# A change to a kernel

A Trainium2 kernel in raw Bass. Each change is traced through the code before it is run; then its result is given, and at the end why.

## The inputs

The reference program's inputs, by name, type and shape:

~~~text
x: float32 [8, 256, 256]
ctx_1024: float32 [8, 256, 256]
mask_BxS2_bk0: bool [8, 256]
L0_xattn_sa_wq: float32 [256, 1024]
L0_xattn_sa_wk: float32 [256, 1024]
L0_xattn_sa_wv: float32 [256, 1024]
L0_xattn_sa_wo: float32 [1024, 256]
L0_xattn_sa_bo: float32 [256]
L0_xattn_ca_wq: float32 [256, 1024]
L0_xattn_ca_wk: float32 [256, 1024]
L0_xattn_ca_wv: float32 [256, 1024]
L0_xattn_ca_wo: float32 [1024, 256]
L0_xattn_ca_bo: float32 [256]
L0_xattn_ln1_g: float32 [256]
L0_xattn_ln1_b: float32 [256]
L0_xattn_ln2_g: float32 [256]
L0_xattn_ln2_b: float32 [256]
L0_xattn_ln3_g: float32 [256]
L0_xattn_ln3_b: float32 [256]
L0_xattn_fc1_w: float32 [256, 1024]
L0_xattn_fc1_b: float32 [1024]
L0_xattn_fc2_w: float32 [1024, 256]
L0_xattn_fc2_b: float32 [256]
L0_ffn_w1s: float32 [256, 1024]
L0_ffn_w2s: float32 [256, 1024]
L0_ffn_w3s: float32 [1024, 256]
L0_ffn_W1: float32 [8, 256, 1024]
L0_ffn_W2: float32 [8, 256, 1024]
L0_ffn_W3: float32 [8, 1024, 256]
L0_ffn_Wg: float32 [256, 8]
~~~

## The kernel

This version passes the check below. Parts that the changes do not touch are left out, as marked.

~~~python
from contextlib import ExitStack
import concourse.bass as bass
from concourse import mybir
F32 = mybir.dt.float32
F32R = mybir.dt.float32r
BF16 = mybir.dt.bfloat16
I32 = mybir.dt.int32
U8 = mybir.dt.uint8
ACT = mybir.ActivationFunctionType
ALU = mybir.AluOpType
AX = mybir.AxisListType
P = 128
B, S, D = 8, 256, 256
T = B * S
H, DH = 16, 64
INNER = H * DH
FF = 1024
E = 8
KC = D // P
ST = S // P
PAIRS = H // 2
GROUPS = 4
HG = H // GROUPS
FC = FF // P
EPS = 1e-5
SCALE = DH ** -0.5
MASKED = -(2.0 ** 126)
LOWEST = -3.0e38
SLOT = 256
SLOTS = T // SLOT + E - 1
TT = T // P
class Links:
    def __init__(self, eng, sem, per_turn=0, turn=0, before=0):
        self.eng, self.sem, self.per_turn, self.turn, self.before, self.n = eng, sem, per_turn, turn, before, 0
    def mark(self, ins):
        ins.then_inc(self.sem, 1)
        self.n += 1
    def join(self):
        self.eng.wait_ge(self.sem, self.turn * self.per_turn + (self.before + self.n))
    def __call__(self, ins):
        self.mark(ins)
        self.join()
    def close(self):
        assert self.n == self.per_turn, (self.n, self.per_turn)
def product(pe, out, stationary, moving, start, stop):
    (wh, wl), (mh, ml) = stationary, moving
    pe.matmul(out, wl, mh, start=start, stop=False, skip_group_check=True)
    pe.matmul(out, wh, ml, start=False, stop=False, skip_group_check=True)
    return pe.matmul(out, wh, mh, start=False, stop=stop, skip_group_check=True)
def make_identity(pool, ident, sem):
    pool.memset(ident, 0.0).then_inc(sem, 1)
    pool.wait_ge(sem, 1)
    pool.affine_select(out=ident, in_=ident, compare_op=ALU.not_equal, fill=1.0, base=0,
                       pattern=[[-1, P]], channel_multiplier=1).then_inc(sem, 1)
def layer_norm(dve, link, gate, x, out, work, squares, stat, veps_ready, rstd_ready, rstd_at, g=None, beta=None):
    n = x.shape[1]
    total, nmean, ssq, veps, rstd = (stat[:, k, 0:n] for k in range(5))
    link(dve.tensor_reduce(total, x, AX.X, ALU.add))
    link(dve.tensor_scalar(nmean, total, -1.0 / D, None, ALU.mult))
    for t in range(n):
        link.mark(dve.tensor_scalar(work[:, t, :], x[:, t, :], nmean[:, t:t + 1], None, ALU.add))
    for t in range(n):
        link.join()
        dve.sem_inc(gate, 1)
        link.mark(dve.tensor_tensor_reduce(squares[:, t, :], work[:, t, :], work[:, t, :], 1.0, 0.0,
                                           ALU.mult, ALU.add, ssq[:, t:t + 1]))
    link.join()
    dve.tensor_scalar(veps, ssq, 1.0 / D, EPS, ALU.mult, ALU.add).then_inc(veps_ready, 1)
    dve.wait_ge(rstd_ready, rstd_at)
    for t in range(n):
        if g is None:
            link.mark(dve.tensor_scalar(out[:, t, :], work[:, t, :], rstd[:, t:t + 1], None, ALU.mult))
        else:
            link.mark(dve.scalar_tensor_tensor(out=out[:, t, :], in0=work[:, t, :],
                                               scalar=rstd[:, t:t + 1], in1=g, op0=ALU.mult, op1=ALU.mult))
# ... lines 76 to 80 left out
def norm_links(n, affine):
    return 2 + 3 * n + (n if affine else 0)
def load_weights(nc, weights, prefix):
    PIECE = 2048
    with ExitStack() as ctx:
# ... lines 86 to 90 left out
        for w, (hi, lo) in weights:
            k, n = w.shape
            step = PIECE // n
            for c in range(0, k // P, step):
                pieces.append((w.rearrange("(c p) n -> p c n", p=P)[:, c:c + step, :], n,
                               hi[:, c * n:(c + step) * n], lo[:, c * n:(c + step) * n]))
        with nc.Block() as block:
            @block.sync
            def _(sp):
                for i, (src, n, _, _) in enumerate(pieces):
                    if i >= 3:
                        sp.wait_ge(lo_ready, i - 2)
                    sp.dma_start(raw[i % 3][:, :].rearrange("p (c n) -> p c n", n=n), src).then_inc(landed[i % 3], 16)
            @block.scalar
            def _(act):
                for i, (_, _, hi, _) in enumerate(pieces):
                    act.wait_ge(landed[i % 3], 16 * (i // 3 + 1))
                    act.activation(hi, raw[i % 3][:, :], ACT.Copy).then_inc(hi_ready, 1)
            @block.vector
            def _(dve):
                for i, (_, _, hi, lo) in enumerate(pieces):
                    dve.wait_ge(hi_ready, i + 1)
                    dve.tensor_tensor(lo, raw[i % 3][:, :], hi.bitcast(F32), ALU.subtract).then_inc(lo_ready, 1)
def attention(nc, name, cross, x_rows, ctx_rows, mask, wq, wk, wv, wo, bo, g, beta, out_rows):
    with ExitStack() as ctx:
        def sb(n, shape, dt=F32):
            return ctx.enter_context(nc.sbuf_tensor(f"{name}_{n}", shape, dt))
        def psum(n):
            return ctx.enter_context(nc.psum_tensor(f"{name}_{n}", [P, 512], F32))
        def sem(n):
            return ctx.enter_context(nc.semaphore(f"{name}_{n}"))
        def split(n, shape):
            return sb(n + "_hi", shape, F32R), sb(n + "_lo", shape, F32R)
        WQ, WK, WV, WO = (split(n, [P, KC * INNER]) for n in ("wq", "wk", "wv", "wo"))
        load_weights(nc, list(zip((wq, wk, wv, wo), (WQ, WK, WV, WO))), name)
        def wpart(W, c, a, b):
            return tuple(w[:, c * INNER + a:c * INNER + b] for w in W)
        NSRC = 2 if cross else 1
        xin = [sb(f"xin{i}", [P, ST, D]) for i in range(NSRC)]
        qrow = sb("qrow", [P, ST, D]) if not cross else xin[0]
        resid = sb("resid", [P, ST, D])
        XT = [split(f"xt{i}", [P, KC, S]) for i in range(NSRC)]
        QT, KVT = XT[0], XT[-1]
        VP = split("vpad", [P, 2, ST, HG, P])
        QK = split("qk", [P, 2, 2, S])
        SM = sb("scores", [P, 2, ST, S])
        PR = sb("probs", [P, 2, ST, S])
        PT = split("probs_t", [P, 2, ST, S])
        OT = split("heads_t", [P, PAIRS, S])
        y, ywork, yout = sb("y", [P, ST, D]), sb("ywork", [P, ST, D]), sb("yout", [P, ST, D])
        mask8, maskf = sb("mask8", [P, T], U8), sb("maskf", [P, S])
        bo_b, g_b, beta_b = sb("bo_b", [P, D]), sb("g_b", [P, D]), sb("beta_b", [P, D])
        ident = sb("ident", [P, P])
        mx, nb, sums, inv = (sb(n, [P, 2, ST]) for n in ("mx", "nb", "sums", "inv"))
        stat, statx = sb("stat", [P, 5, ST]), sb("statx", [P, 5, ST])
        mhalf = sb("mhalf", [P, ST])
        ps_pj = [psum(f"ps_pj{i}") for i in range(2)]
        ps_s = [psum(f"ps_s{i}") for i in range(2)]
        ps_t = [psum(f"ps_t{i}") for i in range(2)]
        ps_pv, ps_aux = psum("ps_pv"), psum("ps_aux")
        const_in, id_ready, pad_ready, half_ready = sem("const_in"), sem("id_ready"), sem("pad_ready"), sem("half_ready")
        x_in = [sem(f"x_in{i}") for i in range(NSRC)]
        y_stored, y_ready = sem("y_stored"), sem("y_ready")
        resid_ready, qrow_ready = sem("resid_ready"), sem("qrow_ready")
        tr_done, tr_hi, tr_lo = sem("tr_done"), sem("tr_hi"), sem("tr_lo")
        pj_done, pj_hi, pj_lo = sem("pj_done"), sem("pj_hi"), sem("pj_lo")
        s_done, max_ready, exp_ready, norm_ready = sem("s_done"), sem("max_ready"), sem("exp_ready"), sem("norm_ready")
        inv_ready, norm2_ready = sem("inv_ready"), sem("norm2_ready")
        t_done, t_hi, t_lo = sem("t_done"), sem("t_hi"), sem("t_lo")
        pv_done, o_hi, o_lo = sem("pv_done"), sem("o_hi"), sem("o_lo")
        out_done, out_used = sem("out_done"), sem("out_used")
        veps_ready, rstd_ready = sem("veps_ready"), sem("rstd_ready")
# ... lines 163 to 178 stand in the diff
            for dst, src in ((bo_b, bo), (g_b, g), (beta_b, beta)):
                sp.dma_start(dst[:, :], src.partition_broadcast(P)).then_inc(const_in, 16)
            sp.dma_start(mask8[:, :], mask.rearrange("b s -> (b s)").partition_broadcast(P)).then_inc(const_in, 16)
        @block.gpsimd
        def _(pool):
            make_identity(pool, ident[:, :], id_ready)
            pool.memset(mhalf[:, :], -0.5).then_inc(half_ready, 1)
# ... lines 186 to 411 stand in the diff
                    for t in range(ST):
                        for odd in range(2):
                            last = dve.tensor_tensor(vpad_half(VP[1], k, t, odd), v_half(ps_pj[m % 2], t, odd),
                                                     vpad_half(VP[0], k, t, odd).bitcast(F32), ALU.subtract)
                else:
                    last = dve.tensor_tensor(QK[1][:, k % 2, :, :].rearrange("p a s -> p (a s)"), ps_pj[m % 2][:, :],
# ... lines 418 to 441 stand in the diff
                    last = dve.tensor_scalar(PR[:, n % 2, t, :], PR[:, n % 2, t, :], inv[:, n % 2, t:t + 1], None, ALU.mult)
                last.then_inc(norm2_ready, 1)
            def lo_of_probs(b, n):
                dve.wait_ge(t_hi, H * b + n + 1)
                dve.tensor_tensor(PT[1][:, n % 2, :, :].rearrange("p a s -> p (a s)"), ps_t[n % 2][:, :],
                                  PT[0][:, n % 2, :, :].rearrange("p a s -> p (a s)").bitcast(F32),
                                  ALU.subtract).then_inc(t_lo, 1)
            def lo_of_pair(b, pair):
                dve.wait_ge(o_hi, PAIRS * b + pair + 1)
                dve.tensor_tensor(OT[1][:, pair, :], ps_pv[:, 0:S], OT[0][:, pair, :].bitcast(F32),
                                  ALU.subtract).then_inc(o_lo, 1)
            def residual_sum(link, b):
                dve.wait_ge(out_done, b + 1)
                dve.wait_ge(resid_ready, ST * (b + 1))
                link(dve.tensor_tensor(y[:, :, :].rearrange("p t d -> p (t d)"), ps_aux[:, :],
                                       resid[:, :, :].rearrange("p t d -> p (t d)"), ALU.add))
                dve.sem_inc(out_used, 1)
            def output_norm(link, b):
# ... lines 460 to 498 stand in the diff
        partial_rows, slot_rows):
    NT, N, BLOCKS = 4, 512, T // 512
    with ExitStack() as ctx:
        def sb(n, shape, dt=F32):
            return ctx.enter_context(nc.sbuf_tensor(f"{name}_{n}", shape, dt))
        def psum(n):
            return ctx.enter_context(nc.psum_tensor(f"{name}_{n}", [P, 512], F32))
        def sem(n):
            return ctx.enter_context(nc.semaphore(f"{name}_{n}"))
        def split(n, shape):
            return sb(n + "_hi", shape, F32R), sb(n + "_lo", shape, F32R)
        FC1, FC2, W1, W2, W3 = (split(n, [P, 2048]) for n in ("fc1", "fc2", "w1", "w2", "w3"))
        load_weights(nc, list(zip((fc1, fc2, w1s, w2s, w3s), (FC1, FC2, W1, W2, W3))), name)
        WG, wg_raw = split("wg", [P, KC * E]), sb("wg_raw", [P, KC, E])
        hin, xin = sb("hin", [P, NT, D]), sb("xin", [P, NT, D])
        XT = split("xt", [P, KC, N])
        GT = split("gt", [P, FC, N])
        G, A = sb("g", [P, 2, N]), sb("a", [P, 2, N])
        y, ywork, ynorm, squares = (sb(n, [P, NT, D]) for n in ("y", "ywork", "ynorm", "squares"))
        x2, xn2, part = (sb(n, [P, NT, D]) for n in ("x2", "xn2", "part"))
        b1, b2_b, g_b, beta_b = sb("b1", [P, FC]), sb("b2_b", [P, D]), sb("g_b", [P, D]), sb("beta_b", [P, D])
        ident, zeros, stat, mhalf = sb("ident", [P, P]), sb("zeros", [P, 768]), sb("stat", [P, 5, NT]), sb("mhalf", [P, NT])
        ps_u, ps_v, ps_d = ([psum(f"ps_{k}{i}") for i in range(2)] for k in "uvd")
        ps_l = psum("ps_l")
        const_in, wg_in, id_ready, half_ready = sem("const_in"), sem("wg_in"), sem("id_ready"), sem("half_ready")
        zero_ready, zeroed = sem("zero_ready"), sem("zeroed")
        h_in, x_in, rows_used = sem("h_in"), sem("x_in"), sem("rows_used")
        xn2_ready, part_ready, xn2_stored, part_stored = sem("xn2_ready"), sem("part_ready"), sem("xn2_stored"), sem("part_stored")
        tr_done, tr_hi, tr_lo = sem("tr_done"), sem("tr_hi"), sem("tr_lo")
        up_done, gelu_ready, act_lo = sem("up_done"), sem("gelu_ready"), sem("act_lo")
        down_done, logits_done, wg_ready = sem("down_done"), sem("logits_done"), sem("wg_ready")
        veps_ready, rstd_ready = sem("veps_ready"), sem("rstd_ready")
        dve_links, dve_gate, pool_gate = sem("dve_links"), sem("dve_gate"), sem("pool_gate")
        block = ctx.enter_context(nc.Block())
        @block.sync
        def _(sp):
            for dst, src in ((b2_b, fc2_b), (g_b, g), (beta_b, beta)):
                sp.dma_start(dst[:, :], src.partition_broadcast(P)).then_inc(const_in, 16)
            with nc.allow_non_contiguous_dma(reason="1024 biases, once"):
                sp.dma_start(b1[:, :], fc1_b.rearrange("(m p) -> p m", p=P)).then_inc(const_in, 16)
# ... lines 539 to 545 left out
        def _(pool):
            make_identity(pool, ident[:, :], id_ready)
# ... lines 548 to 550 left out
            def load(t):
                pool.dma_start(hin[:, :, :], h_rows(t)).then_inc(h_in, 16)
                pool.dma_start(xin[:, :, :], x_rows(t)).then_inc(x_in, 16)
            load(0)
            with pool.Fori(0, BLOCKS) as t:
                for k in range(2):
                    pool.wait_ge(veps_ready, 2 * t + k + 1)
                    pool.tensor_tensor(stat[:, 4, :], stat[:, 3, :], mhalf[:, :], ALU.pow).then_inc(rstd_ready, 1)
                    if k == 0:
                        pool.wait_ge(rows_used, t + 1)
                        pool.sem_inc(pool_gate, 1)
                        load(pool.snap((t + 1) % BLOCKS))
                pool.wait_ge(xn2_ready, t + 1)
                pool.sem_inc(pool_gate, 1)
                pool.dma_start(normed_rows(t), xn2[:, :, :]).then_inc(xn2_stored, 16)
                pool.wait_ge(part_ready, t + 2)
                pool.sem_inc(pool_gate, 1)
                pool.dma_start(partial_rows(t), part[:, :, :]).then_inc(part_stored, 16)
                pool.wait_ge(xn2_stored, 16 * (t + 1))
                pool.sem_inc(pool_gate, 1)
                pool.wait_ge(part_stored, 16 * (t + 1))
                pool.sem_inc(pool_gate, 1)
            pool.wait_ge(h_in, 16 * (BLOCKS + 1))
            pool.wait_ge(x_in, 16 * (BLOCKS + 1))
        @block.tensor
        def _(pe):
            pe.wait_ge(id_ready, 2)
            pe.wait_ge(wg_ready, 2)
            with pe.Fori(0, BLOCKS) as t:
                for k, (src, ups, down) in enumerate(((hin, ((FC1, ps_u),), FC2), (xn2, ((W1, ps_u), (W2, ps_v)), W3))):
# ... lines 581 to 585 left out
                    for c in range(KC):
                        for i in range(NT):
                            last = pe.transpose(ps_d[c][:, i * P:(i + 1) * P], src[:, i, c * P:(c + 1) * P], ident[:, :])
                        last.then_inc(tr_done, 1)
                    pe.wait_ge(tr_lo, 2 * KC * t + KC * (k + 1))
                    if k:
                        for i in range(NT):
                            for c in range(KC):
                                last = product(pe, ps_l[:, i * E:(i + 1) * E], tuple(w[:, c, i * P:(i + 1) * P] for w in XT),
                                               tuple(w[:, c * E:(c + 1) * E] for w in WG), c == 0 and i == 0, c == KC - 1)
                        last.then_inc(logits_done, 1)
                    for m in range(FC):
                        if m >= 2:
                            pe.wait_ge(act_lo, 2 * FC * t + FC * k + m - 1)
                        for W, bank in ups:
                            for c in range(KC):
                                last = product(pe, bank[m % 2][:, :], tuple(w[:, c * FF + m * P:c * FF + (m + 1) * P] for w in W),
                                               tuple(w[:, c, :] for w in XT), c == 0, c == KC - 1)
                        last.then_inc(up_done, 1)
                    for m in range(FC):
                        pe.wait_ge(act_lo, 2 * FC * t + FC * k + m + 1)
                        for i in range(NT):
                            last = product(pe, ps_d[i // 2][:, (i % 2) * D:(i % 2 + 1) * D],
                                           tuple(w[:, m, i * P:(i + 1) * P] for w in GT),
                                           tuple(w[:, m * D:(m + 1) * D] for w in down), m == 0 and i % 2 == 0, m == FC - 1)
                    last.then_inc(down_done, 1)
        @block.scalar
        def _(act):
            act.wait_ge(const_in, 64)
            act.wait_ge(wg_in, 16)
            act.activation(WG[0][:, :], wg_raw[:, :, :].rearrange("p c e -> p (c e)"), ACT.Copy).then_inc(wg_ready, 1)
            with act.Fori(0, BLOCKS) as t:
                for k in range(2):
                    for c in range(KC):
                        act.wait_ge(tr_done, 2 * KC * t + KC * k + c + 1)
                        act.activation(XT[0][:, c, :], ps_d[c][:, :], ACT.Copy).then_inc(tr_hi, 1)
                    for m in range(FC):
# ... lines 623 to 625 left out
                        act.activation(G[:, m % 2, :], ps_u[m % 2][:, :], ACT.Gelu,
                                       bias=b1[:, m:m + 1] if k == 0 else 0.0).then_inc(gelu_ready, 1)
        @block.vector
        def _(dve):
            per_turn = FC + 2 + NT + norm_links(NT, True) + 1 + norm_links(NT, False) + 2 * FC + 1 + 2
# ... lines 631 to 633 left out
            dve.wait_ge(const_in, 64)
            dve.sem_inc(part_ready, 1)
            with dve.Fori(0, BLOCKS) as t:
                link = Links(dve, dve_links, per_turn, t)
                for k in range(2):
                    for c in range(KC):
# ... lines 640 to 676 left out
def route(nc, logits, position, slot_expert, normed, slot_rows):
    with ExitStack() as ctx:
        def sb(n, shape, dt=F32):
            return ctx.enter_context(nc.sbuf_tensor(f"route_{n}", shape, dt))
        def sem(n):
            return ctx.enter_context(nc.semaphore(f"route_{n}"))
        rows = sb("rows", [P, TT, D])
        expert_no, slot_no, step_no = sb("expert_no", [P, TT, E]), sb("slot_no", [P, SLOTS, E]), sb("step_no", [P, E, T // SLOT])
        before, ones = sb("before", [P, P], BF16), sb("ones", [P, P], BF16)
        top, key, first = sb("top", [P, TT]), sb("key", [P, TT, E]), sb("first", [P, TT])
# ... lines 687 to 691 left out
        rows_in, consts, pool_links, dve_links = sem("rows_in"), sem("consts"), sem("pool_links"), sem("dve_links")
# ... lines 693 to 755 left out
def experts(nc, slot_expert, w1, w2, w3, slot_rows, slot_out):
    with ExitStack() as ctx:
        def sb(n, shape, dt=F32):
            return ctx.enter_context(nc.sbuf_tensor(f"moe_{n}", shape, dt))
# ... lines 760 to 766 left out
        xin, yout, ident = sb("xin", [P, NT, D]), sb("yout", [P, NT, D]), sb("ident", [P, P])
# ... lines 768 to 770 left out
        ps_u, ps_v, ps_d, ps_t = [psum(f"u{i}") for i in range(2)], [psum(f"v{i}") for i in range(2)], psum("d"), psum("t")
        raw_in = [sem(f"raw_in{i}") for i in range(3)]
        w_hi, w_lo = [sem(f"w_hi{i}") for i in range(3)], [sem(f"w_lo{i}") for i in range(3)]
        id_ready, x_in, tr_done, tr_hi, tr_lo = sem("id_ready"), sem("x_in"), sem("tr_done"), sem("tr_hi"), sem("tr_lo")
        up_done, gelu_ready, act_lo, down_done = sem("up_done"), sem("gelu_ready"), sem("act_lo"), sem("down_done")
        y_ready, y_stored, dve_links = sem("y_ready"), sem("y_stored"), sem("dve_links")
        sp_gate, pool_gate, yout_free = sem("sp_gate"), sem("pool_gate"), sem("yout_free")
# ... lines 778 to 782 left out
            def load(slot):
                e = sp.value_load(slot_expert[0:1, bass.ds(slot, 1)], min_val=0, max_val=E - 1)
                for k in range(3):
                    n = srcs[k].shape[3]
                    sp.dma_start(raw[:, k, :].rearrange("p (o c n) -> p o c n", o=1, n=n), srcs[k][:, bass.ds(e, 1), :, :])\
                        .then_inc(raw_in[k], 16)
# ... lines 789 to 797 left out
            def load(s):
                pool.dma_start(xin[:, :, :], slot_rows[bass.ds(s * SLOT, SLOT), :].rearrange("(t p) d -> p t d", p=P))\
                    .then_inc(x_in, 16)
# ... lines 801 to 803 left out
            def store(s):
                pool.wait_ge(y_ready, s + 2)
                pool.sem_inc(pool_gate, 1)
                pool.dma_start(slot_out[bass.ds(s * SLOT, SLOT), :].rearrange("(t p) d -> p t d", p=P), yout[:, :, :])\
                    .then_inc(y_stored, 16)
# ... lines 809 to 830 left out
            def transposes(at):
                pe.wait_ge(x_in, 16 * at)
                for c in range(KC):
                    for t in range(NT):
                        last = pe.transpose(ps_t[:, c * SLOT + t * P:c * SLOT + (t + 1) * P], xin[:, t, c * P:(c + 1) * P], ident[:, :])
                last.then_inc(tr_done, 1)
# ... lines 837 to 865 left out
            def hi_of_transposes(at):
                act.wait_ge(tr_done, at)
                act.activation(XT[0][:, :, :].rearrange("p c s -> p (c s)"), ps_t[:, :], ACT.Copy).then_inc(tr_hi, 1)
# ... lines 869 to 893 left out
            def lo_of_transposes(at):
                dve.wait_ge(tr_hi, at)
                dve.tensor_tensor(XT[1][:, :, :].rearrange("p c s -> p (c s)"), ps_t[:, :],
                                  XT[0][:, :, :].rearrange("p c s -> p (c s)").bitcast(F32), ALU.subtract).then_inc(tr_lo, 1)
# ... lines 898 to 906 left out
            def store(s):
                dve.wait_ge(down_done, s + 1)
                dve.wait_ge(yout_free, s + 1)
                dve.tensor_copy(yout[:, :, :].rearrange("p t d -> p (t d)"), ps_d[:, :]).then_inc(y_ready, 1)
# ... lines 911 to 924 left out
        rows = ctx.enter_context(nc.sbuf_tensor("comb_rows", [P, TT, D], F32))
# ... lines 926 to 988 left out
~~~

## The check

Each version is built for the chip and then run in the instruction-level simulator with its race detector on. The run must end, and the outputs must be finite and agree with the reference within bounds. A version can fail by a data race, a semaphore race, a deadlock, NaN or inf, wrong values, a read of memory that it has not written, or a refusal by the build. The simulator fills memory that was never written with NaN and refuses most reads of bytes that still belong to an earlier tile.

## Change 1, to the kernel above

~~~diff
--- before.py
+++ after.py
@@ -163,16 +163,32 @@
         vepsx_ready, rstdx_ready = sem("vepsx_ready"), sem("rstdx_ready")
         dve_links, dve_gate, pool_gate = sem("dve_links"), sem("dve_gate"), sem("pool_gate")
         NPJ = GROUPS + PAIRS
-        PJ = [("v", 0, -1), ("qk", 0, -1), ("qk", 1, -1)]
-        for n in range(H):
-            if n % HG == 1 and n // HG + 1 < GROUPS:
+        PJ = [("v", 0, H - 3), ("qk", 0, H - 3), ("qk", 1, H - 1)]
+        for n in range(H - 3):
+            if n % HG == 1:
                 PJ.append(("v", n // HG + 1, n))
-            if n % 2 == 1 and (n + 3) // 2 < PAIRS:
+            if n % 2 == 1:
                 PJ.append(("qk", (n + 3) // 2, n))
+        AHEAD = 3
         assert len(PJ) == NPJ
-        NORM_AT, PREPARE_AT = 3, H // 2
-        def projections(step):
-            return [(m, what, k) for m, (what, k, at) in enumerate(PJ) if at == step]
+        OUT_AT, SUM_AT, RESID_AT, LOAD_AT, NORM_AT, STORE_AT, PREPARE_AT, TRANSPOSE_AT = 1, 2, 3, 4, 4, 5, 7, H - 5
+        def projections(step, last):
+            return [(int(m < AHEAD), m, what, k) for m, (what, k, at) in enumerate(PJ)
+                    if at == step and not (last and m < AHEAD)]
+        def projected(what, k):
+            return 1 + next(m for m, x in enumerate(PJ) if x[:2] == (what, k))
+        def ahead(b, n, last):
+            if n < H:
+                return [(b, n)]
+            return [] if last else [(b + 1, n - H)]
+        def wait(eng, sem, value):
+            if not (isinstance(value, int) and value <= 0):
+                eng.wait_ge(sem, value)
+        def turns(eng, turn):
+            turn(0, True, False)
+            with eng.Fori(1, B - 1) as b:
+                turn(b, False, False)
+            turn(B - 1, False, True)
         block = ctx.enter_context(nc.Block())
         @block.sync
         def _(sp):
@@ -186,226 +202,221 @@
             for vp in VP:
                 pool.memset(vp[:, :, :, :, :].rearrange("p a b c d -> p (a b c d)").bitcast(F32), 0.0).then_inc(pad_ready, 1)
             pool.wait_ge(half_ready, 1)
-            def load(rows, first=False):
+            def load(b):
                 for i, src in enumerate((x_rows, ctx_rows)[:NSRC]):
-                    pool.dma_start(xin[i][:, :, :], src(rows)).then_inc(x_in[i], 16)
+                    pool.dma_start(xin[i][:, :, :], src(b)).then_inc(x_in[i], 16)
             def power(st, ready, done, at):
                 pool.wait_ge(ready, at)
                 pool.tensor_tensor(st[:, 4, :], st[:, 3, :], mhalf[:, :], ALU.pow).then_inc(done, 1)
-            load(0)
-            if not cross:
-                power(statx, vepsx_ready, rstdx_ready, 1)
-            pool.wait_ge(const_in, 64)
             def normalise(b, n):
                 pool.wait_ge(inv_ready, H * b + n + 1)
                 pool.sem_inc(pool_gate, 1)
                 pool.tensor_scalar(PR[:, n % 2, 0, :], PR[:, n % 2, 0, :], inv[:, n % 2, 0:1], None, ALU.mult)\
                     .then_inc(norm_ready, 1)
-            def turn(b, first=False):
-                normalise(b, 0)
+            def store(b):
+                pool.wait_ge(y_ready, b + 1)
+                pool.sem_inc(pool_gate, 1)
+                pool.dma_start(out_rows(b), yout[:, :, :]).then_inc(y_stored, 16)
+            def turn(b, first, last):
                 for n in range(H):
-                    if n + 1 < H:
-                        normalise(b, n + 1)
-                    if n == 1:
+                    for at in ahead(b, n + 1, last):
+                        normalise(*at)
+                    if n == RESID_AT:
                         pool.wait_ge(qrow_ready, b + 1)
                         pool.wait_ge(out_used, b + 1)
                         for t in range(ST):
                             pool.tensor_tensor(resid[:, t, :], qrow[:, t, :], bo_b[:, :], ALU.add).then_inc(resid_ready, 1)
-                    if n == 2:
+                    if n == LOAD_AT and not last:
                         pool.wait_ge(resid_ready, ST * (b + 1))
                         pool.wait_ge(tr_done, NSRC * (b + 1))
                         pool.sem_inc(pool_gate, 1)
-                        load(pool.snap((b + 1) % B) if not first else 1)
+                        load(b + 1)
                     if n == NORM_AT and not first:
                         power(stat, veps_ready, rstd_ready, b)
-                    if n == PREPARE_AT and not cross:
+                    if n == STORE_AT and not first:
+                        store(b - 1)
+                    if n == PREPARE_AT and not cross and not last:
                         power(statx, vepsx_ready, rstdx_ready, b + 2)
-                    if n == NORM_AT + 1 and not first:
-                        pool.wait_ge(y_ready, b)
-                        pool.sem_inc(pool_gate, 1)
-                        pool.dma_start(out_rows(b - 1), yout[:, :, :]).then_inc(y_stored, 16)
                     if n == H - 2 and not first:
                         pool.wait_ge(y_stored, 16 * b)
                         pool.sem_inc(pool_gate, 1)
-            turn(0, True)
-            with pool.Fori(1, B) as b:
-                turn(b)
+            load(0)
+            if not cross:
+                power(statx, vepsx_ready, rstdx_ready, 1)
+            pool.wait_ge(const_in, 64)
+            normalise(0, 0)
+            turns(pool, turn)
             power(stat, veps_ready, rstd_ready, B)
-            pool.wait_ge(y_ready, B)
-            pool.dma_start(out_rows(B - 1), yout[:, :, :]).then_inc(y_stored, 16)
+            store(B - 1)
             pool.wait_ge(y_stored, 16 * B)
-            for i in range(NSRC):
-                pool.wait_ge(x_in[i], 16 * (B + 1))
         @block.tensor
         def _(pe):
-            def transposes(at):
+            def transposes(b):
                 for i in range(NSRC):
                     if cross:
-                        pe.wait_ge(x_in[i], 16 * at)
+                        pe.wait_ge(x_in[i], 16 * (b + 1))
                     else:
-                        pe.wait_ge(qrow_ready, at)
+                        pe.wait_ge(qrow_ready, b + 1)
                     if i:
-                        pe.wait_ge(tr_lo, NSRC * (at - 1) + i)
+                        pe.wait_ge(tr_lo, NSRC * b + i)
                     src = (qrow if i == 0 else xin[i])
                     for c in range(KC):
                         for t in range(ST):
                             last = pe.transpose(ps_aux[:, c * S + t * P:c * S + (t + 1) * P],
                                                 src[:, t, c * P:(c + 1) * P], ident[:, :])
                     last.then_inc(tr_done, 1)
-            pe.wait_ge(id_ready, 2)
-            transposes(1)
-            with pe.Fori(0, B) as b:
+            def project(b, m, what, k):
+                bank = ps_pj[m % 2]
                 pe.wait_ge(tr_lo, NSRC * (b + 1))
-                def project(m, what, k):
-                    bank = ps_pj[m % 2]
-                    if m >= 2:
-                        pe.wait_ge(pj_lo, NPJ * b + m - 1)
-                    if what == "v":
-                        for t in range(ST):
-                            for c in range(KC):
-                                last = product(pe, bank[:, t * 256:(t + 1) * 256],
-                                               tuple(w[:, c, t * P:(t + 1) * P] for w in KVT),
-                                               wpart(WV, c, k * 256, (k + 1) * 256), c == 0 and t == 0, c == KC - 1)
-                    else:
-                        for j, (W, X) in enumerate(((WQ, QT), (WK, KVT))):
-                            for c in range(KC):
-                                last = product(pe, bank[:, j * S:(j + 1) * S], wpart(W, c, k * P, (k + 1) * P),
-                                               tuple(x[:, c, :] for x in X), c == 0 and j == 0, c == KC - 1)
-                    last.then_inc(pj_done, 1)
-                def scores(n):
-                    pair, r = n // 2, DH * (n % 2)
-                    pe.wait_ge(pj_lo, NPJ * b + 1 + PJ.index(next(x for x in PJ if x[:2] == ("qk", pair))))
-                    if n >= 2:
-                        pe.wait_ge(max_ready, H * b + n - 1)
+                wait(pe, pj_lo, NPJ * b + m - 1)
+                if what == "v":
                     for t in range(ST):
-                        last = product(pe, ps_s[n % 2][:, t * S:(t + 1) * S],
-                                       tuple(w[r:r + DH, pair % 2, 0, t * P:(t + 1) * P] for w in QK),
-                                       tuple(w[r:r + DH, pair % 2, 1, :] for w in QK), t == 0, t == ST - 1)
-                    last.then_inc(s_done, 1)
-                def transpose_probs(n):
-                    pe.wait_ge(norm_ready, H * b + n + 1)
-                    pe.wait_ge(norm2_ready, H * b + n + 1)
-                    if n >= 2:
-                        pe.wait_ge(t_lo, H * b + n - 1)
-                    for j in range(ST):
-                        for t in range(ST):
-                            last = pe.transpose(ps_t[n % 2][:, j * S + t * P:j * S + (t + 1) * P],
-                                                PR[:, n % 2, t, j * P:(j + 1) * P], ident[:, :])
-                    last.then_inc(t_done, 1)
-                def attend(n):
-                    pe.wait_ge(t_lo, H * b + n + 1)
-                    if n % HG == 0:
-                        pe.wait_ge(pj_lo, NPJ * b + 1 + PJ.index(next(x for x in PJ if x[:2] == ("v", n // HG))))
-                    if n % 2 == 0 and n >= 2:
-                        pe.wait_ge(o_lo, PAIRS * b + n // 2)
-                    for j in range(ST):
-                        last = product(pe, ps_pv[:, 0:S], tuple(v[:, n // HG % 2, j, n % HG, :] for v in VP),
-                                       tuple(p[:, n % 2, j, :] for p in PT),
-                                       n % 2 == 0 and j == 0, n % 2 == 1 and j == ST - 1)
-                    last.then_inc(pv_done, 1)
-                for m, what, k in projections(-1):
-                    project(m, what, k)
-                scores(0)
-                scores(1)
-                for n in range(H):
-                    for m, what, k in projections(n):
-                        project(m, what, k)
-                    if n + 2 < H:
-                        scores(n + 2)
-                    transpose_probs(n)
-                    if n:
-                        attend(n - 1)
-                pe.wait_ge(out_used, b + 1)
-                transposes(b + 2)
-                attend(H - 1)
+                        for c in range(KC):
+                            last = product(pe, bank[:, t * 256:(t + 1) * 256],
+                                           tuple(w[:, c, t * P:(t + 1) * P] for w in KVT),
+                                           wpart(WV, c, k * 256, (k + 1) * 256), c == 0 and t == 0, c == KC - 1)
+                else:
+                    for j, (W, X) in enumerate(((WQ, QT), (WK, KVT))):
+                        for c in range(KC):
+                            last = product(pe, bank[:, j * S:(j + 1) * S], wpart(W, c, k * P, (k + 1) * P),
+                                           tuple(x[:, c, :] for x in X), c == 0 and j == 0, c == KC - 1)
+                last.then_inc(pj_done, 1)
+            def scores(b, n):
+                pair, r = n // 2, DH * (n % 2)
+                pe.wait_ge(pj_lo, NPJ * b + projected("qk", pair))
+                wait(pe, max_ready, H * b + n - 1)
+                for t in range(ST):
+                    last = product(pe, ps_s[n % 2][:, t * S:(t + 1) * S],
+                                   tuple(w[r:r + DH, pair % 2, 0, t * P:(t + 1) * P] for w in QK),
+                                   tuple(w[r:r + DH, pair % 2, 1, :] for w in QK), t == 0, t == ST - 1)
+                last.then_inc(s_done, 1)
+            def transpose_probs(b, n):
+                pe.wait_ge(norm_ready, H * b + n + 1)
+                pe.wait_ge(norm2_ready, H * b + n + 1)
+                wait(pe, t_lo, H * b + n - 1)
+                for j in range(ST):
+                    for t in range(ST):
+                        last = pe.transpose(ps_t[n % 2][:, j * S + t * P:j * S + (t + 1) * P],
+                                            PR[:, n % 2, t, j * P:(j + 1) * P], ident[:, :])
+                last.then_inc(t_done, 1)
+            def attend(b, n):
+                pe.wait_ge(t_lo, H * b + n + 1)
+                if n % HG == 0:
+                    pe.wait_ge(pj_lo, NPJ * b + projected("v", n // HG))
+                if n % 2 == 0:
+                    wait(pe, o_lo, PAIRS * b + n // 2)
+                for j in range(ST):
+                    last = product(pe, ps_pv[:, 0:S], tuple(v[:, n // HG % 2, j, n % HG, :] for v in VP),
+                                   tuple(p[:, n % 2, j, :] for p in PT),
+                                   n % 2 == 0 and j == 0, n % 2 == 1 and j == ST - 1)
+                last.then_inc(pv_done, 1)
+            def output(b):
                 pe.wait_ge(o_lo, PAIRS * (b + 1))
-                pe.wait_ge(tr_lo, NSRC * (b + 2))
                 for t in range(ST):
                     for c in range(PAIRS):
                         last = product(pe, ps_aux[:, t * D:(t + 1) * D], tuple(o[:, c, t * P:(t + 1) * P] for o in OT),
                                        tuple(w[:, c * D:(c + 1) * D] for w in WO), c == 0 and t == 0, c == PAIRS - 1)
                 last.then_inc(out_done, 1)
+            def turn(b, first, last):
+                for n in range(H):
+                    for later, m, what, k in projections(n, last):
+                        project(b + later, m, what, k)
+                    for at in ahead(b, n + 2, last):
+                        scores(*at)
+                    transpose_probs(b, n)
+                    if n:
+                        attend(b, n - 1)
+                    elif not first:
+                        attend(b - 1, H - 1)
+                    if n == OUT_AT and not first:
+                        output(b - 1)
+                    if n == TRANSPOSE_AT and not last:
+                        pe.wait_ge(out_used, b + 1)
+                        transposes(b + 1)
+            pe.wait_ge(id_ready, 2)
+            transposes(0)
+            for m in range(AHEAD):
+                project(0, m, *PJ[m][:2])
+            scores(0, 0)
+            scores(0, 1)
+            turns(pe, turn)
+            attend(B - 1, H - 1)
+            output(B - 1)
         def vpad_half(vp, g, t, odd):
             return vp[:, g % 2, t, odd:HG:2, DH * odd:DH * odd + DH]
         def v_half(bank, t, odd):
             return bank[:, t * 256:(t + 1) * 256].rearrange("p (h d) -> p h d", d=DH)[:, odd:HG:2, :]
         @block.scalar
         def _(act):
-            def hi_of_transposes(at):
+            def hi_of_transposes(b):
                 for i in range(NSRC):
-                    act.wait_ge(tr_done, NSRC * (at - 1) + i + 1)
+                    act.wait_ge(tr_done, NSRC * b + i + 1)
                     act.activation(XT[i][0][:, :, :].rearrange("p c s -> p (c s)"), ps_aux[:, :], ACT.Copy).then_inc(tr_hi, 1)
-            hi_of_transposes(1)
+            def hi_of_projection(b, m, what, k):
+                act.wait_ge(pj_done, NPJ * b + m + 1)
+                if what == "v":
+                    wait(act, pv_done, H * b + HG * (k - 1))
+                    for t in range(ST):
+                        for odd in range(2):
+                            last = act.activation(vpad_half(VP[0], k, t, odd), v_half(ps_pj[m % 2], t, odd), ACT.Copy)
+                else:
+                    wait(act, s_done, H * b + 2 * (k - 1))
+                    last = act.activation(QK[0][:, k % 2, :, :].rearrange("p a s -> p (a s)"), ps_pj[m % 2][:, :], ACT.Copy)
+                last.then_inc(pj_hi, 1)
+            def exps(b, n):
+                act.wait_ge(max_ready, H * b + n + 1)
+                wait(act, t_done, H * b + n - 1)
+                for t in range(ST):
+                    last = act.activation(PR[:, n % 2, t, :], SM[:, n % 2, t, :], ACT.Exp,
+                                          bias=nb[:, n % 2, t:t + 1], scale=SCALE, accum_out=sums[:, n % 2, t:t + 1])
+                last.then_inc(exp_ready, 1)
+            def hi_of_probs(b, n):
+                act.wait_ge(t_done, H * b + n + 1)
+                wait(act, pv_done, H * b + n - 1)
+                act.activation(PT[0][:, n % 2, :, :].rearrange("p a s -> p (a s)"), ps_t[n % 2][:, :], ACT.Copy).then_inc(t_hi, 1)
+            def hi_of_pair(b, pair):
+                act.wait_ge(pv_done, H * b + 2 * pair + 2)
+                if pair == 0:
+                    wait(act, out_done, b)
+                act.activation(OT[0][:, pair, :], ps_pv[:, 0:S], ACT.Copy).then_inc(o_hi, 1)
+            def turn(b, first, last):
+                for n in range(H):
+                    for later, m, what, k in projections(n, last):
+                        hi_of_projection(b + later, m, what, k)
+                    hi_of_probs(b, n)
+                    if n >= 2 and n % 2 == 0:
+                        hi_of_pair(b, n // 2 - 1)
+                    elif n == 0 and not first:
+                        hi_of_pair(b - 1, PAIRS - 1)
+                    for at in ahead(b, n + 2, last):
+                        exps(*at)
+                    if n == TRANSPOSE_AT and not last:
+                        hi_of_transposes(b + 1)
+            hi_of_transposes(0)
             act.wait_ge(pad_ready, 2)
-            with act.Fori(0, B) as b:
-                def hi_of_projection(m, what, k):
-                    act.wait_ge(pj_done, NPJ * b + m + 1)
-                    if what == "v":
-                        if k >= 2:
-                            act.wait_ge(pv_done, H * b + HG * (k - 1))
-                        for t in range(ST):
-                            for odd in range(2):
-                                last = act.activation(vpad_half(VP[0], k, t, odd), v_half(ps_pj[m % 2], t, odd), ACT.Copy)
-                    else:
-                        if k >= 2:
-                            act.wait_ge(s_done, H * b + 2 * (k - 1))
-                        last = act.activation(QK[0][:, k % 2, :, :].rearrange("p a s -> p (a s)"), ps_pj[m % 2][:, :], ACT.Copy)
-                    last.then_inc(pj_hi, 1)
-                def exps(n):
-                    act.wait_ge(max_ready, H * b + n + 1)
-                    if n >= 2:
-                        act.wait_ge(t_done, H * b + n - 1)
-                    for t in range(ST):
-                        last = act.activation(PR[:, n % 2, t, :], SM[:, n % 2, t, :], ACT.Exp,
-                                              bias=nb[:, n % 2, t:t + 1], scale=SCALE, accum_out=sums[:, n % 2, t:t + 1])
-                    last.then_inc(exp_ready, 1)
-                def hi_of_probs(n):
-                    act.wait_ge(t_done, H * b + n + 1)
-                    if n >= 2:
-                        act.wait_ge(pv_done, H * b + n - 1)
-                    act.activation(PT[0][:, n % 2, :, :].rearrange("p a s -> p (a s)"), ps_t[n % 2][:, :], ACT.Copy).then_inc(t_hi, 1)
-                def hi_of_pair(pair):
-                    act.wait_ge(pv_done, H * b + 2 * pair + 2)
-                    if pair == 0:
-                        act.wait_ge(out_used, b + 1)
-                    act.activation(OT[0][:, pair, :], ps_pv[:, 0:S], ACT.Copy).then_inc(o_hi, 1)
-                for m, what, k in projections(-1):
-                    hi_of_projection(m, what, k)
-                exps(0)
-                exps(1)
-                for n in range(H):
-                    for m, what, k in projections(n):
-                        hi_of_projection(m, what, k)
-                    hi_of_probs(n)
-                    if n >= 2 and n % 2 == 0:
-                        hi_of_pair(n // 2 - 1)
-                    if n + 2 < H:
-                        exps(n + 2)
-                hi_of_transposes(b + 2)
-                hi_of_pair(PAIRS - 1)
+            for m in range(AHEAD):
+                hi_of_projection(0, m, *PJ[m][:2])
+            exps(0, 0)
+            exps(0, 1)
+            turns(act, turn)
+            hi_of_pair(B - 1, PAIRS - 1)
         @block.vector
         def _(dve):
             per_turn = 1 + 2 * H + 1 + norm_links(ST, True) + (0 if cross else norm_links(ST, False))
-            start = 0 if cross else norm_links(ST, False)
-            def lo_of_transposes(at):
+            def lo_of_transposes(b):
                 for i in range(NSRC):
-                    dve.wait_ge(tr_hi, NSRC * (at - 1) + i + 1)
+                    dve.wait_ge(tr_hi, NSRC * b + i + 1)
                     dve.tensor_tensor(XT[i][1][:, :, :].rearrange("p c s -> p (c s)"), ps_aux[:, :],
                                       XT[i][0][:, :, :].rearrange("p c s -> p (c s)").bitcast(F32),
                                       ALU.subtract).then_inc(tr_lo, 1)
-            def prepare(link, at):
-                dve.wait_ge(x_in[0], 16 * at)
-                if cross:
-                    dve.sem_inc(qrow_ready, 1)
-                else:
+            def prepare(link, b):
+                dve.wait_ge(x_in[0], 16 * (b + 1))
+                if not cross:
                     layer_norm(dve, link, dve_gate, xin[0][:, :, :], qrow, ywork, xin[0], statx, vepsx_ready,
-                               rstdx_ready, at)
-                    dve.sem_inc(qrow_ready, 1)
-            prepare(Links(dve, dve_links), 1)
-            dve.wait_ge(const_in, 64)
-            dve.sem_inc(out_used, 1)
-            lo_of_transposes(1)
-            dve.wait_ge(pad_ready, 2)
+                               rstdx_ready, b + 1)
+                dve.sem_inc(qrow_ready, 1)
+            def build_mask(link, b):
+                link(dve.tensor_scalar(maskf[:, :], mask8[:, bass.ds(b * S, S)], MASKED, None, ALU.mult))
             def lo_of_projection(b, m, what, k):
                 dve.wait_ge(pj_hi, NPJ * b + m + 1)
                 if what == "v":
@@ -418,24 +429,22 @@
                                              QK[0][:, k % 2, :, :].rearrange("p a s -> p (a s)").bitcast(F32),
                                              ALU.subtract)
                 last.then_inc(pj_lo, 1)
-            def masked_max(b, link, n):
+            def masked_max(link, b, n):
                 dve.wait_ge(s_done, H * b + n + 1)
                 dve.sem_inc(dve_gate, 1)
-                if n >= 2:
-                    dve.wait_ge(exp_ready, H * b + n - 1)
-                    dve.sem_inc(dve_gate, 1)
+                wait(dve, exp_ready, H * b + n - 1)
+                dve.sem_inc(dve_gate, 1)
                 for t in range(ST):
                     link.mark(dve.tensor_tensor_reduce(SM[:, n % 2, t, :], ps_s[n % 2][:, t * S:(t + 1) * S],
                                                        maskf[:, :], 1.0, LOWEST, ALU.add, ALU.max,
                                                        mx[:, n % 2, t:t + 1]))
                 link.join()
                 dve.tensor_scalar(nb[:, n % 2, :], mx[:, n % 2, :], -SCALE, None, ALU.mult).then_inc(max_ready, 1)
-            def invert(b, n):
+            def normalise(b, n):
                 dve.wait_ge(exp_ready, H * b + n + 1)
                 dve.sem_inc(dve_gate, 1)
-                if n >= 2:
-                    dve.wait_ge(norm_ready, H * b + n - 1)
-                    dve.sem_inc(dve_gate, 1)
+                wait(dve, norm_ready, H * b + n - 1)
+                dve.sem_inc(dve_gate, 1)
                 dve.reciprocal(inv[:, n % 2, :], sums[:, n % 2, :]).then_inc(inv_ready, 1)
                 dve.wait_ge(inv_ready, H * b + n + 1)
                 for t in range(1, ST):
@@ -460,39 +469,51 @@
                 layer_norm(dve, link, dve_gate, y[:, :, :], yout, ywork, y, stat, veps_ready, rstd_ready,
                            b + 1, g_b[:, :], beta_b[:, :])
                 dve.sem_inc(y_ready, 1)
-            def turn(b, link, first=False):
-                link(dve.tensor_scalar(maskf[:, :], mask8[:, bass.ds(b * S, S)], MASKED, None, ALU.mult))
-                for m, what, k in projections(-1):
-                    lo_of_projection(b, m, what, k)
-                masked_max(b, link, 0)
-                masked_max(b, link, 1)
-                if not first:
-                    residual_sum(link, b - 1)
-                invert(b, 0)
-                for n in range(H):
-                    for m, what, k in projections(n):
-                        lo_of_projection(b, m, what, k)
-                    if n + 1 < H:
-                        invert(b, n + 1)
-                    lo_of_probs(b, n)
-                    if n + 2 < H:
-                        masked_max(b, link, n + 2)
-                    if n >= 2 and n % 2 == 0:
-                        lo_of_pair(b, n // 2 - 1)
-                    if n == NORM_AT and not first:
-                        output_norm(link, b - 1)
-                    if n == PREPARE_AT:
-                        prepare(link, b + 2)
-                lo_of_transposes(b + 2)
-                lo_of_pair(b, PAIRS - 1)
-            link = Links(dve, dve_links, before=start)
-            turn(0, link, True)
-            start += link.n
-            with dve.Fori(1, B) as b:
-                link = Links(dve, dve_links, per_turn, b - 1, start)
-                turn(b, link)
+            def turn_with(link):
+                def turn(b, first, last):
+                    for n in range(H):
+                        for later, m, what, k in projections(n, last):
+                            lo_of_projection(b + later, m, what, k)
+                        for at in ahead(b, n + 1, last):
+                            normalise(*at)
+                        lo_of_probs(b, n)
+                        if n == H - 2 and not last:
+                            build_mask(link, b + 1)
+                        for at in ahead(b, n + 2, last):
+                            masked_max(link, *at)
+                        if n >= 2 and n % 2 == 0:
+                            lo_of_pair(b, n // 2 - 1)
+                        elif n == 0 and not first:
+                            lo_of_pair(b - 1, PAIRS - 1)
+                        if n == SUM_AT and not first:
+                            residual_sum(link, b - 1)
+                        if n == NORM_AT and not first:
+                            output_norm(link, b - 1)
+                        if n == PREPARE_AT and not last:
+                            prepare(link, b + 1)
+                        if n == TRANSPOSE_AT and not last:
+                            lo_of_transposes(b + 1)
+                return turn
+            link = Links(dve, dve_links)
+            prepare(link, 0)
+            dve.wait_ge(const_in, 64)
+            dve.sem_inc(out_used, 1)
+            lo_of_transposes(0)
+            dve.wait_ge(pad_ready, 2)
+            build_mask(link, 0)
+            for m in range(AHEAD):
+                lo_of_projection(0, m, *PJ[m][:2])
+            masked_max(link, 0, 0)
+            masked_max(link, 0, 1)
+            normalise(0, 0)
+            turn_with(link)(0, True, False)
+            before = link.n
+            with dve.Fori(1, B - 1) as b:
+                link = Links(dve, dve_links, per_turn, b - 1, before)
+                turn_with(link)(b, False, False)
                 link.close()
-            link = Links(dve, dve_links, before=start + (B - 1) * per_turn)
+            link = Links(dve, dve_links, before=before + (B - 2) * per_turn)
+            turn_with(link)(B - 1, False, True)
             residual_sum(link, B - 1)
             output_norm(link, B - 1)
 def mlp(nc, name, x_rows, h_rows, fc1, fc1_b, fc2, fc2_b, g, beta, w1s, w2s, w3s, wg, logits, normed_rows,
~~~

### Trace

1. The hunks, in order.
 - Schedule: `PJ` gets projections 0..2 at steps 13, 13, 15 for the next batch; new `AHEAD`, `projections(step, last)`, `projected`, `ahead`, `wait`, `turns`.
 - Pool: `load(b)`, `store`, `normalise` one head ahead across batches; RESID_AT 3, LOAD_AT 4, STORE_AT 5, PREPARE_AT 7.
 - PE: `transposes(b+1)` into `ps_aux` at step 11, `output(b-1)` into `ps_aux` at step 1, scores two ahead, projections across batches.
 - ACT: the same shifts; `hi_of_pair(0)` now waits on `out_done`.
 - DVE: mask rebuilt at n=14, `residual_sum` at n=2, `output_norm` at 4, `prepare` at 7, link counts.

2. `PJ` count. H-3=13, so n=0..12. The v entries come at n=1,5,9 with k=1,2,3. The qk entries come at odd n=1,3,5,7,9,11 with k=2..7. That is 3+3+6=12=NPJ. Order: v0, qk0, qk1, v1(1), qk2(1), qk3(3), v2(5), qk4(5), qk5(7), v3(9), qk6(9), qk7(11). Bank is m%2, and NPJ is even, so parity continues over batches.

3. Are projections early enough? `scores(b, n+2)` at step n for pair p=(n+2)/2 needs qk p; qk 7 is at 11 and scores 14 at step 12. qk 2 is at step 1, scores 4 at step 2. For the next batch qk0 is at 13, scores(b+1,0) at 14; qk1 at 15, scores(b+1,2) at the next step 0. `scores(0,0)` in the prologue has all three. The order holds.

4. QK slot reuse. hi of qk k in slot k%2 waits `s_done >= H*b + 2*(k-1)`. For k=0 in b+1: 16(b+1)-2, i.e. scores 13 of b, the last of pair 6, slot 0. k=1: 16(b+1), heads 14 and 15, slot 1. Scores(b,14) are issued at step 12 and (b,15) at step 13 after the projections of 13; qk1 of b+1 comes at 15. The lo half on DVE waits `pj_hi`. No cycle: qk0 at step 13 needs scores 13, issued at step 11.

5. VP slot reuse. v0 of b+1 waits `pv_done >= 16(b+1)+4*(-1)` = 16b+12, so heads 0..11 are done; slot 0 holds group 2, heads 8..11. attend(b,11) is issued at step 12, before step 13. v1 of b+1 waits 16(b+1), needing attend(b,15), issued on PE at the next step 0, before ACT's step 1. v1 occupies slot 1 with group 3 heads 12..15. v2 waits 16b+4, attend(b,3) at step 4, fine at 5. v3 waits 8, attend 7 at step 8, fine at 9. PE issues project v1 at step 1, and its bank `ps_pj[1]` must be free.

6. PE bank waits: project m waits `pj_lo >= 12b+m-1`. For m=0 of b+1: 12b+11, all through qk6, bank 0's previous tenant being m=10. Good. For m=0,1 in batch 0 the value is -1 or 0 and is skipped. In turn b=0, `projections` calls with b+later=1 are integers.

7. XT reuse. `transposes(b+1)` at step 11 rewrites `ps_aux`, then ACT writes XT hi after `tr_done`. XT of b is last read by project qk7 at step 11, before the transposes in PE order. ACT waits only `tr_done`, posted by the last transpose; the Trainium skill says matmuls start and complete in program order, so qk7's reads are over. With cross, i=1 waits `tr_lo` of i=0. KVT and QT are also covered.

8. Is `ps_aux` free? Output(b-1) at step 1, DVE `residual_sum` at n=2 then `sem_inc(out_used)`. `out_used` begins at 1, after the sum of b-1 it is b+1, so `wait_ge(out_used, b+1)` at step 11 holds. Before output(b-1) at step 1, the preceding tenant is the transposes of b at step 11 of turn b-1. Their readers are ACT hi and DVE lo. `output` waits only `o_lo >= 8b`, but project(b,0) at step 13 already waited `tr_lo >= NSRC*(b+1)` on PE. For output(B-1), no transposes follow step 11 of turn B-2, so it is also covered.

9. OT reuse. `hi_of_pair(b,0)` waits `out_done >= b` for writing OT slot 0; it runs at step 2 of turn b, after PE's output(b-1) at step 1. The last pair of b-1 is written at step 0. lo follows `o_hi`. At b=0 the value is 0, skipped. PE attend(b,2) at step 3 waits `o_lo >= 8b+1`. attend(b,0) at step 1 waits `o_lo >= 8b`, the pair 7 of b-1, whose hi ACT does at step 0 after attend(b-1,15) at PE step 0. Output at step 1 follows attend(b,0), which overwrites `ps_pv` only.

10. Step 0 cycle check. PE step 0: scores(b,2) waits `max_ready >= 16b+1`, max(b,0), which DVE did at step 14 of b-1. transpose_probs(b,0) needs norm(b,0) by pool at step 15. ACT step 0: hi_of_probs(b,0) waits `t_done`, `pv_done >= 16b-1` (attend(b-1,14), step 15). hi_of_pair(b-1,7) needs `pv_done` 16b; PE attend(b-1,15) waits `t_lo` 16b, DVE step 15. Closed. DVE step 0: normalise(b,1) needs exps(b,1), ACT step 15, before. lo_of_pair at end of step 0 needs ACT's. Then exps(b,2) needs `t_done >= 16b+1` and max(b,2). No ring.

11. Mask. maskf is rebuilt at n=14 with the slice b+1, before masked_max(b+1,0). The last user of b's mask is masked_max(b,15), at n=13, joined through `link.join()`. The `tensor_scalar` write to maskf follows reads of prior instructions that have completed, and `link` waits afterwards. At the last turn no mask is built.

12. Pool at step 3: `qrow_ready >= b+1` and `out_used >= b+1`. The second needs DVE's sum of b-1 at n=2, which needs `out_done >= b` from PE step 1 and `resid_ready >= 2b`. Does pool block DVE? Pool's step 2 normalise(b,3) came earlier. DVE step 2 needs PE output(b-1), which needs ACT's pair 7 at step 0. PE output precedes PE step 2; PE step 1 attend(b,0) needs DVE step 0. Closed. For cross, qrow is xin[0], and load at step 4 waits `resid_ready` and `tr_done >= NSRC*(b+1)`, reading finished. `tr_done` for b arrives at step 11 of b-1. For non-cross, xin[0] is also the squares buffer of layer norm b, whose DVE reads and writes ended before `qrow_ready`; `veps_ready` sits after the join.

13. `qrow` overwritten by prepare(b+1) at DVE n=7, non-cross: the previous readers are the transposes of b (PE) and resid of b (pool step 3). prepare waits `x_in[0] >= 16(b+2)`, posted by a load issued after pool waited `resid_ready` and `tr_done`. For cross, `dve.sem_inc(qrow_ready, 1)` fires after x_in. Is the earlier qrow wait met? Same count, b+2. The load at pool step 4 precedes prepare at 7.

14. ywork is shared by output_norm(b-1) at 4 and prepare(b+1) at 7. output_norm's final marked writes into yout have no join of their own unless in the left-out lines after the loop; both affine and plain counts appear in `norm_links`: 2+3n+n(affine). Printed links are 2+n+n+n, and the affine extra n is the beta add, left out. prepare's next `link` joins them before ywork is rewritten. For prepare the final scaled writes precede `sem_inc(qrow_ready)` in both versions; the deciding line 76-80 is left out.

15. yout: output_norm(b-1) at step 4 writes yout; store(b-2)'s DMA must be done. Pool waits `y_stored >= 16(b-1)` at step 14 of turn b-1, then `pool_gate`, then normalise(b-1,15) was issued earlier, normalise(b,0) at step 15 and `rstd_ready` power at 4 come after. yout is written after `rstd_ready`, hence ordered. In turn b=1, no store yet exists, and `n == H-2` waits 16. In the last block, power(B) follows the wait at step 14 for 16*(B-1), store(B-2) at step 5. Closed.

16. rstd counts: statx power `b+2` matches `rstdx_ready, b+1` with b→b+1. output_norm waits `b+1`; pool power(…, b) at turn b, for b-1. Pool at step 4 for b: power waits `veps_ready >= b` after the load. DVE's step 4 output_norm follows normalise(b,5), which needs `norm_ready` only to 16b+4, and exps(b,5) at ACT step 3. Pool step 4 already did normalise(b,5), which needs DVE's inv(5), issued earlier in step 4. Closed.

17. Link counts in the middle turn: mask 1, max 2 per head ×16=32, sum 1, affine norm, plain norm if not cross. This equals `per_turn`. `before = link.n` counts prologue and turn 0. In b=0, `link` has turn=0; `join` values are n. Last: before+(B-2)*per_turn; Fori(1,7) gives 6 trips=B-2. Right.

18. Semaphore gates. `wait` with b=0, n=0 skips `exp_ready`, yet `dve.sem_inc(dve_gate, 1)` runs anyway; nothing printed waits on the gate. `isinstance(value, int)` for a loop register is false, so the wait is real; with b≥1 every such value is positive. In the prologue masked_max(0,0) has -1, skipped. `turn(B-1)` gets ints.

19. SM reuse: masked_max(b,n) waits `exp_ready >= n-1`, matching the reader. PR reuse: exps waits `t_done` n-1. `nb` slot: same wait as SM. `sums` slot: exps(n) rewrites sums read by reciprocal(n-2); `t_done` n-1 follows norm. `inv` slot: normalise(n) waits `norm_ready >= n-1` for the pool reader; DVE's own reader of inv is the `tensor_scalar` of n-2 with `norm2_ready`. exps(n) waited `t_done` for n-2, which needs `norm2_ready`, so `exp_ready` closes it. ps_s: scores waits max n-1.

20. mask8 dynamic slice: `bass.ds((b+1)*S, S)` for b up to 6 ends at 8*256=2048=T. `load(b+1)` passes a loop expression b+1 ≤ 7 where the old code used `pool.snap` for the modulo; the range is inside. The rows lambdas are left out, but `out_rows(b - 1)` was already an expression.

21. Forecast: no fault is found. The riskiest access is output(b-1) into `ps_aux` after dropping its `tr_lo` wait; it is closed by `pe.wait_ge(tr_lo, NSRC * (b + 1))` in `project` at step 13. Residual doubt sits in cross-turn engine ordering and left-out norm lines. The version is expected to pass.

Verdict before the run: it passes the check (chance of passing: 80 in 100).

### Result

The version deadlocked.

~~~text
DeadlockException: Deadlock detected!
simulate(): machine quiescent with 41 timeline(s) still parked — deadlock:
  core 0 I-2179: parked on SemWait { wait: SyncWait { sync_type: semaphore, id: 131, ant_name: Some("sa_o_lo"), wait_mode: sem_ge_imm, wait_value: Some(64), wait_reg: None }, receive_overhead_ns: 29 }
  core 0 I-2196: parked on DeviceA
~~~

## Trying a fix

The first parked wait is on `sa_o_lo` for 64. With `PAIRS` = 8 and `B` = 8, `pe.wait_ge(o_lo, PAIRS * (b + 1))` asks for 64 in `output(B - 1)`. Only `lo_of_pair` raises `o_lo`. Change 1 moved a batch's pair 7 into step 0 of the next turn, under `elif n == 0 and not first`. Turn 0 therefore gives 7 increments and each of the other seven turns gives 8, so the total stops at 63. The last batch has no next turn. ACT makes up for that with `hi_of_pair(B - 1, PAIRS - 1)` and PE with `attend(B - 1, H - 1)`, but DVE goes straight to `residual_sum`, which waits for the `out_done` that PE cannot post. The repair must supply the missing low half before that wait. The second parked line is cut.

~~~diff
--- before.py
+++ after.py
@@ -515,4 +515,5 @@
             link = Links(dve, dve_links, before=before + (B - 2) * per_turn)
             turn_with(link)(B - 1, False, True)
+            lo_of_pair(B - 1, PAIRS - 1)
             residual_sum(link, B - 1)
             output_norm(link, B - 1)
~~~

The added call waits for `o_hi` 64, which ACT's last call posts after `attend(B - 1, H - 1)`, and then raises `o_lo` to 64. `output`, `residual_sum`, `output_norm` and the last store can follow. It marks no link, so the link counts stay as they are, and it takes no memory. The remaining risk is a fault later on, above all in the attention with `cross` set, whose two transposes share `ps_aux`; its waits close on paper. Chance of passing: 88 in 100.

The patched version passed the check.

The passing run confirms the cause, and the check found no other fault; the calls of `attention` stand in left-out lines, so the printed code does not show that the run covers `cross`. The patched version was not run on a chip. The line cures the fault: it performs the missing subtraction and raises `o_lo` by it, with no bare increment or relaxed wait. It adds no order beyond what the last output product needs, and gives up no part of the change. No other printed place needs mending.

## Why change 1 failed

For a wait for at least a count, the increments that can arrive before it have to add up to at least that count. Here this is arithmetic from the code, and the runs bear it out. Before the change `turn` ended with `lo_of_pair(b, PAIRS - 1)`, so every batch closed its own pairs and none depended on a later turn. A chip would hang too (not run): the Trainium skill's page on debugging hangs lists an unsatisfiable set of semaphore waits as a cause.

The trace in hindsight. Step 9 went wrong by following only the middle of the pipeline: "the pair 7 of b-1, whose hi ACT does at step 0". It assumed that a following turn closes each batch's pair 7, and did not run batch 7. It also tracked ACT's half and left DVE's at "lo follows `o_hi`". Setting the code after the last turn side by side for PE, ACT and DVE would have shown the gap.

Step 17 visited the last DVE turn but checked only the `Links` base. Steps 10 and 12 ruled out rings around a turn's steps, which says nothing of a missing increment.

Step 15's "no store yet exists" holds in turn b=1 only up to n = 5, where `store(0)` is issued, after the `yout` write that DVE makes at n = 4 and before the wait for 16 at n = 14. Its conclusion stands.

Step 8 gives the wrong reason for `output(B - 1)`. The previous tenant of `ps_aux` there is `output(B - 2)`, read by `residual_sum(link, B - 2)`. DVE joins that read before it issues the later `lo_of_pair` calls of the same turn, so in the patched version the `o_lo` wait covers it.

To carry over. When a change defers a batch's last work item into the next turn, compare the code after the final turn on every engine, and total each semaphore's increments against its largest wait.
